# A change to a kernel

A Trainium2 kernel in raw Bass. Each change is traced through the code before it is run; then its result is given, and at the end why.

## The inputs

From the reference program:

~~~python
kernel_name = 'mk_prb_d1_jaxref_r8_2dfa84'
_drawn_inputs = setup_inputs
def setup_inputs(seed: int=0):
    np.random.seed(seed)
    _w = jnp.asarray
    def _L0_attn_setup():
        import jax, jax.numpy as jnp
        import numpy as np
        D_INNER, DT_RANK, D_STATE = (256, 64, 16)
        B_SZ, L = (2, 128)
        key = jax.random.key(seed)
        ks = jax.random.split(key, 4)
        x = jax.random.normal(ks[0], (B_SZ, L, D_INNER), dtype=jnp.float32)
        W_xproj = jax.random.normal(ks[1], (DT_RANK + 2 * D_STATE, D_INNER), dtype=jnp.float32) * (1.0 / np.sqrt(D_INNER))
        W_dt = jax.random.normal(ks[2], (D_INNER, DT_RANK), dtype=jnp.float32) * (1.0 / np.sqrt(DT_RANK))
        b_dt = jax.random.normal(ks[3], (D_INNER,), dtype=jnp.float32) * 0.01
        A_log = jnp.log(jnp.broadcast_to(jnp.arange(1, D_STATE + 1, dtype=jnp.float32), (D_INNER, D_STATE)))
        D = jnp.ones((D_INNER,), dtype=jnp.float32)
        return {'x': x, 'W_xproj': W_xproj, 'W_dt': W_dt, 'b_dt': b_dt, 'A_log': A_log, 'D': D}
    _L0_attn_in = _L0_attn_setup()
    def _L0_ffn_setup():
        import jax, jax.numpy as jnp
        import numpy as np
        B, S, H = (2, 128, 256)
        E, K = (8, 2)
        F = 176
        FS = 704
        NORM_TOPK = False
        def _swiglu(x, wg, wu, wd):
            return jax.nn.silu(x @ wg) * (x @ wu) @ wd
        key = jax.random.key(seed)
        ks = jax.random.split(key, 9)
        s = 0.02
        return {'hidden_states': jax.random.normal(ks[0], (B, S, H), dtype=jnp.float32), 'Wr': jax.random.normal(ks[1], (H, E), dtype=jnp.float32) * s, 'Wg': jax.random.normal(ks[2], (E, H, F), dtype=jnp.float32) * s, 'Wu': jax.random.normal(ks[3], (E, H, F), dtype=jnp.float32) * s, 'Wd': jax.random.normal(ks[4], (E, F, H), dtype=jnp.float32) * s, 'Sg': jax.random.normal(ks[5], (H, FS), dtype=jnp.float32) * s, 'Su': jax.random.normal(ks[6], (H, FS), dtype=jnp.float32) * s, 'Sd': jax.random.normal(ks[7], (FS, H), dtype=jnp.float32) * s, 'Wsg': jax.random.normal(ks[8], (H, 1), dtype=jnp.float32) * s}
    _L0_ffn_in = _L0_ffn_setup()
    _d = {'L0_attn_x': _L0_attn_in['x'], 'L0_attn_W_xproj': _L0_attn_in['W_xproj'], 'L0_attn_W_dt': _L0_attn_in['W_dt'], 'L0_attn_b_dt': _L0_attn_in['b_dt'], 'L0_attn_A_log': _L0_attn_in['A_log'], 'L0_attn_D': _L0_attn_in['D'], 'L0_ffn_Wr': _L0_ffn_in['Wr'], 'L0_ffn_Wg': _L0_ffn_in['Wg'], 'L0_ffn_Wu': _L0_ffn_in['Wu'], 'L0_ffn_Wd': _L0_ffn_in['Wd'], 'L0_ffn_Sg': _L0_ffn_in['Sg'], 'L0_ffn_Su': _L0_ffn_in['Su'], 'L0_ffn_Sd': _L0_ffn_in['Sd'], 'L0_ffn_Wsg': _L0_ffn_in['Wsg']}
    _x0 = _d['L0_attn_x']
    _d['L0_attn_x'] = jax.random.normal(jax.random.fold_in(jax.random.key(seed), 1), (2, 512, 256), dtype=_x0.dtype)
    del _x0
    return _d
def setup_inputs(seed=0):
    import zlib
    import numpy as np
    out = dict(_drawn_inputs(seed))
    spreads = {'L0_attn_D': (1.0, 0.6)}
    factors = {'L0_attn_b_dt': 36.513,
     'L0_ffn_Wr': 8.0,
     'L0_ffn_Wg': 8.0,
     'L0_ffn_Wu': 8.0,
     'L0_ffn_Wd': 8.0,
     'L0_ffn_Sg': 8.0,
     'L0_ffn_Su': 8.0,
     'L0_ffn_Sd': 8.0,
     'L0_ffn_Wsg': 8.0}
    for name, (base, spread) in spreads.items():
        noise = np.random.default_rng([zlib.crc32(name.encode()), seed]).standard_normal(out[name].shape)
        drawn = base * np.exp(spread * noise) if base else spread * noise
        out[name] = jnp.asarray(drawn.astype(out[name].dtype))
    for name, factor in factors.items():
        out[name] = (out[name] * factor).astype(out[name].dtype)
    return out
~~~

## The kernel

This version passes the check below. Parts that the changes do not touch are left out, as marked.

~~~python
from contextlib import ExitStack
import concourse.bass as bass
from concourse import mybir
ALU = mybir.AluOpType
ACT = mybir.ActivationFunctionType
AX = mybir.AxisListType
F32 = mybir.dt.float32
F32R = mybir.dt.float32r
BF16 = mybir.dt.bfloat16
P = 128
NB = 2
L = 512
H = 256
KC = H // P
TB = L // P
NT = NB * TB
R = 64
N = 16
# ... lines 19 to 21 left out
F = FS + E * FE
TAIL = F - N * P
TOPK = 2
EPS = 1e-5
# ... lines 26 to 31 stand in the diff
    with ctx:
        def sb(name, shape, dt=F32):
            return ctx.enter_context(nc.sbuf_tensor(name, shape, dt))
        def sem(name):
            return ctx.enter_context(nc.semaphore(name))
        def sems(name, n):
            return [sem(f"{name}{k}") for k in range(n)]
        ps = ctx.enter_context(nc.psum_tensor("ps", [P, 8, 512], F32))
        xt = sb("xt", [P, NT, H])
        xn = sb("xn", [P, NT, H])
        yacc = sb("yacc", [P, NT, H])
        xnT = sb("xnT", [P, KC, NB * L])
        xh = sb("xh", [P, KC, NB * L], F32R)
        xl = sb("xl", [P, KC, NB * L], F32R)
        delta = sb("delta", [P, KC, NB * L])
        u = sb("u", [P, KC, NB * L])
        soft = sb("soft", [P, KC, NB * L])
        dtr = sb("dtr", [R, NB, L])
        wsm_s = sb("wsm_s", [P, KC, SM])
        wdel_s = sb("wdel_s", [P, KC, R])
# ... lines 52 to 59 stand in the diff
        sel = sb("sel", [SK, N * P + F], BF16)
# ... lines 61 to 67 stand in the diff
        sm = sb("sm", [P, NT, SM])
        rmx = sb("rmx", [P, NT])
        lg = sb("lg", [P, NT, E + 1])
# ... lines 71 to 76 left out
        zt = sb("zt", [P, NT, PARTS, STP])
        raw = sb("raw", [SK, NB, 2, L])
        stack = sb("stack", [SK, NB, 2, L], BF16)
        mid = sb("mid", [SK, L], BF16)
        rest = sb("rest", [SK, L])
        bb = sb("bb", [P, 2, L])
        bx = sb("bx", [P, 2, KC, L])
        h = sb("h", [P, 2, KC, L])
        th = sb("th", [P, 2, L])
        us = sb("us", [P, 2, L])
        cb = sb("cb", [P, 2, L])
        ag = sb("ag", [P, 2, L])
        hid = sb("hid", [P, 2, L])
        wg_r = sb("wg_r", [P, 2, 2, KC, P])
        wg_h = sb("wg_h", [P, 2, 2, KC, P], F32R)
        wg_l = sb("wg_l", [P, 2, 2, KC, P], F32R)
        wd_r = sb("wd_r", [P, 2, H])
        x_in = sems("x_in", NB)
        con_in, wsm_in, wdel_in, wb_in, wdt_in = map(sem, ("con_in", "wsm_in", "wdel_in", "wb_in", "wdt_in"))
        bdt_in, alog_in, dsk_in, sel_in = map(sem, ("bdt_in", "alog_in", "dsk_in", "sel_in"))
        wg_in = sems("wg_in", 2)
        wd_in = sems("wd_in", 2)
        stored = sem("stored")
        dve_chain = sem("dve_chain")
# ... lines 101 to 109 stand in the diff
        xl_ready = sem("xl_ready")
        sm_ps = sem("sm_ps")
        dtr_ps = sem("dtr_ps")
        dtr_ready = sem("dtr_ready")
        rb_ps = sem("rb_ps")
        rb_ready = sem("rb_ready")
        z_ps = sem("z_ps")
        z_abs = sem("z_abs")
        z_pos = sem("z_pos")
# ... lines 119 to 125 stand in the diff
        eg_ready = sem("eg_ready")
        zt_ready = sem("zt_ready")
        zt_ps = sem("zt_ps")
        rc_ready = sem("rc_ready")
        sm_copied = sem("sm_copied")
        stack_b = sem("stack_b")
        stack_c = sem("stack_c")
        b_ps = sem("b_ps")
        b_copied = sem("b_copied")
        bx_ready = sem("bx_ready")
        c_ps = sem("c_ps")
        c_copied = sem("c_copied")
        dA_ready = sem("dA_ready")
        scanned = sem("scanned")
# ... lines 140 to 145 stand in the diff
        tanh_ready = sem("tanh_ready")
        us_ready = sem("us_ready")
        ag_ready = sem("ag_ready")
        q_ready = sem("q_ready")
# ... lines 150 to 156 stand in the diff
            return slice(TB * b, TB * b + TB)
        def tokens(b):
            return slice(L * b, L * b + L)
        def state(b, n0, i):
            return N * b + n0 + 2 * i
        def chunk(b, n0, i):
            return (N + 1) * b + n0 + 2 * i
        def chunk_slot(b, n0):
            return ((N + 1) * b + n0) % 2
        def chunk_use(b, n0, i):
            return ((N + 1) * b + n0) // 2 + i + 1
        def after(b, n0):
# ... lines 169 to 175 stand in the diff
            with eng.Fori(0, N // 2 - 2) as i:
                step(b, 2, i)
                step(b, 3, i)
            for n0 in range(N - 2, N + 1):
                step(b, n0, 0)
                between(b, n0)
        block = ctx.enter_context(nc.Block())
        @block.sync
        def _(sp):
            xv = x.rearrange("(t p) d -> p t d", p=P)
            ov = out.rearrange("(t p) d -> p t d", p=P)
# ... lines 187 to 202 stand in the diff
                    src = wgu[bass.ds(n, 1)].rearrange("a p g k f -> (a p) g k f")
                    sp.dma_start(wg_r[:, slot, :, :, :], src).then_inc(wg_in[slot], 16)
                if not first:
                    sp.wait_ge(down_done, m - 1)
                if n0 == N:
                    sp.dma_start(wd_r[0:TAIL, slot, :], wd[N * P:F, :]).then_inc(wd_in[slot], 16)
                else:
                    sp.dma_start(wd_r[:, slot, :], wd[bass.ds(n * P, P), :]).then_inc(wd_in[slot], 16)
            def store(b):
                for k in range(2):
                    t = slice(TB * b + 2 * k, TB * b + 2 * k + 2)
# ... lines 214 to 325 stand in the diff
                act.wait_ge(z_abs, KC * (b + 1))
                act.activation(c, c, ACT.Exp, scale=-1.0).then_inc(act_chain, 1)
            def soft_log(b):
                c = soft[:, :, tokens(b)]
                act.wait_ge(act_chain, b + 1)
                act.activation(c, c, ACT.Ln, bias=1.0).then_inc(soft_ready, 1)
# ... lines 332 to 366 stand in the diff
                    act.wait_ge(delta_ready, b + 1)
                if b == 0 and n0 == 0:
                    act.wait_ge(A_ready, 1)
                else:
                    act.wait_ge(scanned, KC * (s - 1) + kc + 1)
                n = n0 + 2 * i
                act.activation(ps[:, DA + kc, :], delta[:, kc, tokens(b)], ACT.Exp,
                               scale=A[:, bass.ds(kc * N + n, 1)]).then_inc(dA_ready, 1)
# ... lines 375 to 412 stand in the diff
        def _(dve):
            chain = [0]
            def link(ins):
                chain[0] += 1
# ... lines 417 to 422 stand in the diff
                link(last)
# ... lines 424 to 441 stand in the diff
                link(dve.tensor_tensor(rest[:, :], r, s, ALU.subtract))
                link(dve.tensor_copy(mid[:, :], rest[:, :]))
                dve.tensor_copy(s[STP:2 * STP, :], mid[STP:2 * STP, :])
                dve.tensor_tensor(s[2 * STP:SK, :], rest[2 * STP:SK, :], mid[2 * STP:SK, :], ALU.subtract)\
                   .then_inc(done, 1)
                dve.wait_ge(done, b + 1)
# ... lines 448 to 454 stand in the diff
                dve.wait_ge(soft_ready, b + 1)
                dve.wait_ge(z_pos, KC * (b + 1))
                dve.tensor_tensor(delta[:, :, c], delta[:, :, c], soft[:, :, c], ALU.add).then_inc(delta_ready, 1)
            def logits(b):
                t = tiles(b)
                dve.wait_ge(sm_ps, TB * (b + 1))
                dve.tensor_copy(sm[:, t, :], ps[:, SMALL[b], 0:TB * SMP]
                                .rearrange("p (t c) -> p t c", c=SMP)[:, :, 0:SM]).then_inc(sm_copied, 1)
                dve.wait_ge(sm_copied, b + 1)
# ... lines 464 to 466 left out
                dve.tensor_scalar(lg[:, t, E], sm[:, t, SM_G], -1.0, 80.0, ALU.mult, ALU.min).then_inc(lg_ready, 1)
# ... lines 468 to 488 left out
            def low_w(b, n0, i):
                m, slot = chunk(b, n0, i), chunk_slot(b, n0)
                w = slice(0, rows_of(n0))
# ... lines 492 to 556 stand in the diff
                for k in range(2):
                    t = slice(TB * b + 2 * k, TB * b + 2 * k + 2)
                    dve.tensor_tensor(yacc[:, t, :], yacc[:, t, :], acc[:, 2 * k:2 * k + 2, :], ALU.add)\
                       .then_inc(y_final, 1)
            def step(b, n0, i):
# ... lines 562 to 584 stand in the diff
        @block.tensor
# ... lines 586 to 611 stand in the diff
                    t = TB * b + j
                    for kc in range(KC):
                        last = pe.matmul(ps[:, SMALL[b], SMP * j:SMP * j + SM], xnT[:, kc, t * P:(t + 1) * P],
                                         wsm_s[:, kc, :], start=kc == 0, stop=kc == KC - 1)
                    last.then_inc(sm_ps, 1)
            def turn_weights(b, bank):
                pe.wait_ge(zt_ready, b + 1)
                for j in range(TB):
                    last = pe.transpose(ps[0:SK, bank, j * P:(j + 1) * P],
# ... lines 621 to 643 stand in the diff
                s, slot = state(b, n0, i), n0 % 2
# ... lines 645 to 647 left out
                else:
                    pe.wait_ge(y_added, s)
# ... lines 650 to 652 left out
                last.then_inc(hT_ready, 1)
            def project(b, n0, which):
                slot = chunk_slot(b, n0)
                bank, done = ((GB, g_ready), (UB, u_ready))[which]
                c = tokens(b)
                for kc in range(KC):
                    for k, (w, xs) in enumerate(((wg_h, xh), (wg_h, xl), (wg_l, xh))):
# ... lines 660 to 727 stand in the diff
def kernel(L0_attn_x, L0_attn_W_xproj, L0_attn_W_dt, L0_attn_b_dt, L0_attn_A_log, L0_attn_D, L0_ffn_Wr,
# ... lines 729 to 733 left out
    def f(a):
        return np.asarray(a)
# ... lines 736 to 744 left out
    selectors = (np.arange(SK)[:, None] % STP == picked[None, :]).astype(ml_dtypes.bfloat16)
    arrays = {
# ... lines 747 to 751 left out
        "wdel": wx[:R].T.reshape(KC, P, R).transpose(1, 0, 2),
        "wb": np.tile(wx[R:], (PARTS, 1)).T.reshape(KC, P, SK).transpose(1, 0, 2),
# ... lines 754 to 760 stand in the diff
    arrays = {k: np.ascontiguousarray(v) for k, v in arrays.items()}
# ... lines 762 to 768 left out
~~~

## The check

Each version is built for the chip and then run in the instruction-level simulator with its race detector on. The run must end, and the outputs must be finite and agree with the reference within bounds. A version can fail by a data race, a semaphore race, a deadlock, NaN or inf, wrong values, a read of memory that it has not written, or a refusal by the build. The simulator fills memory that was never written with NaN and refuses most reads of bytes that still belong to an earlier tile. The race detector takes semaphore waits and drains, with what follows from them, as order. Queue order serves between TensorE's matmuls and transposes, except in the row-tile case below; on another engine it does not order a compute instruction's write after an earlier compute instruction's read, whatever the distance. It also counts as data races, when nothing orders them, two engines on one PSUM bank and 32-partition quadrant, reads included; two matmuls from different row tiles of one tiling mode into one bank and quadrant; and two Pool instructions in which different Q7 cores both read or both write the same 16 partitions, the cores being counted from each operand's start partition. A wait on an engine's compute instruction covers its earlier compute instructions. Most reads of SBUF or PSUM bytes last written under another tensor's name are refused, padding included.

## Change 1, to the kernel above

~~~diff
--- before.py
+++ after.py
@@ -26,6 +26,7 @@
 SM_R, SM_G, SM_C, SM, SMP = 0, E, E + 1, E + 1 + N, 32
 PARTS, STP = 3, 32
 SK = PARTS * STP
+WARM = 16
 DA, HT, GB, UB, ACC = 0, 2, 4, 5, 6
 def build(nc, x, wgu, wgu_tail, wd, wsm, wdel, wb, wdt, bdt, alog, dskip, consts, selectors, out):
     ctx = ExitStack()
@@ -52,8 +53,10 @@
         wb_s = sb("wb_s", [P, KC, SK])
         wdt_s = sb("wdt_s", [R, KC, P])
         bdt_s = sb("bdt_s", [P, KC])
+        dsk_s = sb("dsk_s", [P, KC])
         A = sb("A", [P, KC * N])
-        dsk = sb("dsk", [P, H])
+        dd = sb("dd", [P, KC, P])
+        warm = sb("warm", [P, L], BF16)
         con = sb("con", [P, P + E * E])
         ident = con[:, 0:P]
         lower = con[:, P:P + E * E].rearrange("p (a b) -> p a b", a=E)
@@ -61,7 +64,7 @@
         stats = sb("stats", [P, NT, 6])
         mv = sb("mv", [P, NT, 2])
         ve = sb("ve", [P, NT])
-        sd = sb("sd", [P, NT])
+        ln_v = sb("ln_v", [P, TB])
         rs = sb("rs", [P, NT])
         rt = sb("rt", [P, NT])
         nm = sb("nm", [P, NT])
@@ -101,9 +104,11 @@
         act_chain = sem("act_chain")
         pool_chain = sem("pool_chain")
         ve_ready = sem("ve_ready")
-        sd_ready = sem("sd_ready")
+        root_ready = sem("root_ready")
+        lnv_ready = sem("lnv_ready")
         nm_ready = sem("nm_ready")
-        xn_ready = sems("xn_ready", NB)
+        xn_dve = sem("xn_dve")
+        xn_act = sem("xn_act")
         xnT_ps = sem("xnT_ps")
         xnT_ready = sems("xnT_ready", KC)
         xh_ready = sem("xh_ready")
@@ -119,7 +124,9 @@
         soft_ready = sem("soft_ready")
         delta_ready = sem("delta_ready")
         u_written = sems("u_written", NB)
-        yinit_ready = sem("yinit_ready")
+        dd_ready = sem("dd_ready")
+        warm_ready = sem("warm_ready")
+        zt_zero = sem("zt_zero")
         A_exp = sem("A_exp")
         A_ready = sem("A_ready")
         lg_ready = sem("lg_ready")
@@ -140,6 +147,7 @@
         hT_ready = sem("hT_ready")
         y_added = sem("y_added")
         wh_ready = sem("wh_ready")
+        wl_first = sems("wl_first", 2)
         wl_ready = sem("wl_ready")
         g_ready = sem("g_ready")
         u_ready = sem("u_ready")
@@ -150,7 +158,8 @@
         hid_ready = sem("hid_ready")
         down_done = sem("down_done")
         y_final = sem("y_final")
-        SMALL = (UB, ACC + 1)
+        TURNED, FULL = (0, HT), (0, HT)
+        LOW, SMALL, RAWB = (GB, HT), (UB, ACC + 1), (ACC, ACC)
         hT = ps[:, HT:HT + 2, :].rearrange("p a (j d) -> p (a j) d", d=H)
         acc = ps[:, ACC:ACC + 2, :].rearrange("p a (j d) -> p (a j) d", d=H)
         def tiles(b):
@@ -169,7 +178,7 @@
             return (b, n0 + 1) if n0 < N else (b + 1, 0)
         def rows_of(n0):
             return P if n0 < N else TAIL
-        def steps(eng, b, step, between):
+        def steps(eng, b, step, between=lambda b, n0: None):
             for n0 in range(2):
                 step(b, n0, 0)
                 between(b, n0)
@@ -187,16 +196,17 @@
             sp.dma_start(xt[:, tiles(0), :], xv[:, tiles(0), :]).then_inc(x_in[0], 16)
             sp.dma_start(con[:, :], consts).then_inc(con_in, 16)
             sp.dma_start(wdel_s[:, :, :], wdel).then_inc(wdel_in, 16)
-            sp.dma_start(xt[:, tiles(1), :], xv[:, tiles(1), :]).then_inc(x_in[1], 16)
+            sp.dma_start(wsm_s[:, :, :], wsm).then_inc(wsm_in, 16)
             sp.dma_start(wb_s[:, :, :], wb).then_inc(wb_in, 16)
             sp.dma_start(wdt_s[:, :, :], wdt).then_inc(wdt_in, 16)
-            sp.dma_start(wsm_s[:, :, :], wsm).then_inc(wsm_in, 16)
             def load(b, n0, i):
                 m, slot = chunk(b, n0, i), chunk_slot(b, n0)
                 n = n0 + 2 * i
                 first = b == 0 and n0 < 2
-                if not first:
-                    sp.wait_ge(wl_ready, m - 1)
+                if b == 0 and n0 in (2, 3):
+                    sp.wait_ge(wl_first[slot], 1)
+                elif not first:
+                    sp.wait_ge(wl_ready, m - 3)
                 if n0 == N:
                     sp.dma_start(wg_r[:, slot, :, :, 0:TAIL], wgu_tail).then_inc(wg_in[slot], 16)
                 else:
@@ -214,112 +224,113 @@
                     sp.wait_ge(y_final, 2 * b + k + 1)
                     sp.dma_start(ov[:, t, :], yacc[:, t, :]).then_inc(stored, 16)
             for b in range(NB):
-                load(b, 0, 0)
-                load(b, 1, 0)
-                with sp.Fori(0, N // 2 - 1) as i:
-                    load(b, 2, i)
-                    load(b, 3, i)
+                for n0 in range(4):
+                    load(b, n0, 0)
+                    if b == 0 and n0 == 0:
+                        sp.dma_start(xt[:, tiles(1), :], xv[:, tiles(1), :]).then_inc(x_in[1], 16)
+                with sp.Fori(0, N // 2 - 2) as i:
+                    load(b, 4, i)
+                    load(b, 5, i)
                 load(b, N, 0)
             for b in range(NB):
                 store(b)
             sp.wait_ge(stored, 16 * 2 * NB)
         @block.gpsimd
         def _(pool):
-            chain = [0]
-            def link(ins):
-                chain[0] += 1
-                ins.then_inc(pool_chain, 1)
-                pool.wait_ge(pool_chain, chain[0])
-            def start_y(b):
-                t = tiles(b)
-                for s in xn_ready if b else xn_ready[:1]:
-                    pool.wait_ge(s, TB)
-                link(pool.tensor_tensor(yacc[:, t, :], xn[:, t, :], dsk[:, None, :].to_broadcast([P, TB, H]),
-                                        ALU.mult))
-                pool.tensor_tensor(yacc[:, t, :], yacc[:, t, :], xt[:, t, :], ALU.add).then_inc(yinit_ready, 1)
             def low_x(b):
                 c = tokens(b)
                 pool.wait_ge(xh_ready, b + 1)
                 pool.tensor_tensor(xl[:, :, c], xnT[:, :, c], xh[:, :, c].bitcast(F32), ALU.subtract)\
                     .then_inc(xl_ready, 1)
-            pool.wait_ge(dsk_in, 16)
-            start_y(0)
-            low_x(0)
-            start_y(1)
-            low_x(1)
+            def low_w(n0):
+                pool.wait_ge(wh_ready, n0 + 1)
+                pool.tensor_tensor(wg_l[:, n0, :, :, :], wg_r[:, n0, :, :, :],
+                                   wg_h[:, n0, :, :, :].bitcast(F32), ALU.subtract).then_inc(wl_first[n0], 1)
+            def drift(b):
+                c = tokens(b)
+                pool.wait_ge(delta_ready, b + 1)
+                pool.tensor_tensor(u[:, :, c], delta[:, :, c], xnT[:, :, c], ALU.mult).then_inc(u_written[b], 1)
             def drive(b, n0, i):
                 s = state(b, n0, i)
                 slot = n0 % 2
                 pool.wait_ge(b_copied, s + 1)
-                if b == 0 and n0 < 2:
-                    pool.wait_ge(u_written[0], 1)
-                else:
+                if not (b == 0 and n0 < 2):
                     pool.wait_ge(scanned, KC * (s - 1))
-                if b and n0 == 0:
+                if n0 == 0:
                     pool.wait_ge(u_written[b], 1)
                 bs = bb[:, slot, :]
                 pool.tensor_tensor(bx[:, slot, :, :], u[:, :, tokens(b)],
                                    bs[:, None, :].to_broadcast([P, KC, L]), ALU.mult).then_inc(bx_ready, 1)
-            def hidden(b, n0, i):
-                m, slot = chunk(b, n0, i), chunk_slot(b, n0)
-                r = slice(0, rows_of(n0))
+            def weigh(b, n0, i):
+                m, slot, r = chunk(b, n0, i), chunk_slot(b, n0), rows_of(n0)
                 pool.wait_ge(us_ready, m + 1)
                 pool.wait_ge(c_copied, m + 1)
-                pool.tensor_tensor(us[r, slot, :], us[r, slot, :], cb[r, slot, :], ALU.mult).then_inc(q_ready, 1)
+                pool.tensor_tensor(us[0:r, slot, :], us[0:r, slot, :], cb[0:r, slot, :], ALU.mult)\
+                    .then_inc(q_ready, 1)
+            def hidden(b, n0, i):
+                m, slot, r = chunk(b, n0, i), chunk_slot(b, n0), rows_of(n0)
                 pool.wait_ge(q_ready, m + 1)
                 pool.wait_ge(ag_ready, m + 1)
-                if not (b == 0 and n0 == 0):
+                if not (b == 0 and n0 < 2):
                     pool.wait_ge(down_done, m - 1)
-                pool.tensor_tensor(hid[r, slot, :], ag[r, slot, :], us[r, slot, :], ALU.mult).then_inc(hid_ready, 1)
+                pool.tensor_tensor(hid[0:r, slot, :], ag[0:r, slot, :], us[0:r, slot, :], ALU.mult)\
+                    .then_inc(hid_ready, 1)
             def step(b, n0, i):
                 nb, nn = after(b, n0)
+                weigh(b, n0, i)
                 if nn < N and nb < NB:
                     drive(nb, nn, i)
                 hidden(b, n0, i)
             def between(b, n0):
-                if b + 1 < NB and n0 == N - 1:
-                    c = tokens(b + 1)
-                    pool.wait_ge(delta_ready, b + 2)
-                    pool.tensor_tensor(u[:, :, c], delta[:, :, c], xnT[:, :, c], ALU.mult)\
-                        .then_inc(u_written[b + 1], 1)
+                if b + 1 < NB and n0 == N - 2:
+                    drift(b + 1)
+            pool.memset(warm[:, :], 0.0).then_inc(warm_ready, 1)
+            pool.memset(zt[:, :, :, :], 0.0).then_inc(zt_zero, 1)
+            low_w(0)
+            low_w(1)
+            low_x(0)
+            drift(0)
             drive(0, 0, 0)
+            low_x(1)
             for b in range(NB):
                 steps(pool, b, step, between)
         @block.scalar
         def _(act):
+            act.dma_start(A[:, :], alog).then_inc(alog_in, 16)
             act.dma_start(bdt_s[:, :], bdt).then_inc(bdt_in, 16)
-            act.dma_start(A[:, :], alog).then_inc(alog_in, 16)
-            act.dma_start(dsk[:, :], dskip[None, :].to_broadcast([P, H])).then_inc(dsk_in, 16)
-            for b in range(NB):
-                act.wait_ge(ve_ready, b + 1)
-                act.activation(sd[:, tiles(b)], ve[:, tiles(b)], ACT.Sqrt).then_inc(sd_ready, 1)
-            act.dma_start(sel[:, :], selectors).then_inc(sel_in, 16)
-            act.wait_ge(alog_in, 16)
-            act.activation(A[:, :], A[:, :], ACT.Exp).then_inc(A_exp, 1)
+            act.dma_start(dsk_s[:, :], dskip).then_inc(dsk_in, 16)
+            def normalise(b):
+                act.wait_ge(nm_ready, b + 1)
+                for t in range(TB * b + 2, TB * b + 4):
+                    act.activation(xn[:, t, :], xt[:, t, :], ACT.Identity, bias=nm[:, t:t + 1], scale=rs[:, t:t + 1])\
+                       .then_inc(xn_act, 1)
             def turned_x(b):
                 act.wait_ge(xnT_ps, b + 1)
-                act.activation(xnT[:, 1, tokens(b)], ps[:, 2 * b + 1, :], ACT.Copy).then_inc(xnT_ready[1], 1)
+                act.activation(xnT[:, 1, tokens(b)], ps[:, TURNED[b] + 1, :], ACT.Copy).then_inc(xnT_ready[1], 1)
             def low_rank(b):
                 act.wait_ge(dtr_ps, b + 1)
-                act.activation(dtr[:, b, :], ps[0:R, 4 + b, :], ACT.Copy).then_inc(dtr_ready, 1)
+                act.activation(dtr[:, b, :], ps[0:R, LOW[b], :], ACT.Copy).then_inc(dtr_ready, 1)
             def high_x(b):
                 for kc in range(KC):
                     act.wait_ge(xnT_ready[kc], b + 1)
                 act.activation(xh[:, :, tokens(b)], xnT[:, :, tokens(b)], ACT.Copy).then_inc(xh_ready, 1)
             def raw_b(b):
                 act.wait_ge(rb_ps, b + 1)
-                act.activation(raw[:, b, 0, :], ps[0:SK, ACC + b, :], ACT.Copy).then_inc(rb_ready, 1)
+                act.activation(raw[:, b, 0, :], ps[0:SK, RAWB[b], :], ACT.Copy).then_inc(rb_ready, 1)
+            def raw_c(b, bank):
+                act.wait_ge(zt_ps, b + 1)
+                act.activation(raw[:, b, 1, :], ps[0:SK, bank, :], ACT.Copy).then_inc(rc_ready, 1)
             def high_w(b, n0, i):
                 m, slot = chunk(b, n0, i), chunk_slot(b, n0)
                 w = slice(0, rows_of(n0))
                 act.wait_ge(wg_in[slot], 16 * chunk_use(b, n0, i))
                 if not (b == 0 and n0 < 2):
-                    act.wait_ge(u_ready, m - 1)
+                    act.wait_ge(g_ready, m - 1)
                 act.activation(wg_h[:, slot, :, :, w], wg_r[:, slot, :, :, w], ACT.Copy).then_inc(wh_ready, 1)
             def soft_abs(b):
                 act.wait_ge(z_ps, b + 1)
                 for kc in range(KC):
-                    act.activation(soft[:, kc, tokens(b)], ps[:, 2 * b + kc, :], ACT.Abs,
+                    act.activation(soft[:, kc, tokens(b)], ps[:, FULL[b] + kc, :], ACT.Abs,
                                    bias=bdt_s[:, kc:kc + 1]).then_inc(z_abs, 1)
             def soft_exp(b):
                 c = soft[:, :, tokens(b)]
@@ -332,35 +343,12 @@
             def router_exp(b):
                 act.wait_ge(lg_ready, b + 1)
                 act.activation(eg[:, tiles(b), :], lg[:, tiles(b), :], ACT.Exp).then_inc(eg_ready, 1)
-            turned_x(0)
-            high_x(0)
-            low_rank(0)
-            raw_b(0)
-            act.wait_ge(nm_ready, 1)
-            for t in range(TB, NT):
-                act.activation(xn[:, t, :], xt[:, t, :], ACT.Identity, bias=nm[:, t:t + 1], scale=rs[:, t:t + 1])\
-                   .then_inc(xn_ready[1], 1)
-            act.wait_ge(bdt_in, 16)
-            soft_abs(0)
-            soft_exp(0)
-            soft_log(0)
-            turned_x(1)
-            high_w(0, 0, 0)
-            high_x(1)
-            low_rank(1)
-            raw_b(1)
-            soft_abs(1)
-            soft_exp(1)
-            router_exp(0)
-            high_w(0, 1, 0)
-            act.wait_ge(zt_ps, 1)
-            act.activation(raw[:, 0, 1, :], ps[0:SK, ACC, :], ACT.Copy).then_inc(rc_ready, 1)
             def b_copy(b, n0, i):
                 s = state(b, n0, i)
                 act.wait_ge(b_ps, s + 1)
-                if not (b == 0 and n0 == 0):
+                if not (b == 0 and n0 < 2):
                     act.wait_ge(bx_ready, s - 1)
-                act.activation(bb[:, n0 % 2, :], ps[:, GB, :], ACT.Copy).then_inc(b_copied, 1)
+                act.activation(bb[:, n0 % 2, :], ps[:, UB, :], ACT.Copy).then_inc(b_copied, 1)
             def decay(b, n0, i, kc):
                 s = state(b, n0, i)
                 if n0 == 0:
@@ -375,38 +363,82 @@
             def c_copy(b, n0, i):
                 m, slot, r = chunk(b, n0, i), chunk_slot(b, n0), rows_of(n0)
                 act.wait_ge(c_ps, m + 1)
-                if not (b == 0 and n0 == 0):
+                if not (b == 0 and n0 < 2):
                     act.wait_ge(q_ready, m - 1)
                 act.activation(cb[0:r, slot, :], ps[0:r, UB, :], ACT.Copy).then_inc(c_copied, 1)
-            def gate_up(b, n0, i):
+            def halve_up(b, n0, i):
+                m, slot, r = chunk(b, n0, i), chunk_slot(b, n0), rows_of(n0)
+                act.wait_ge(u_ready, m + 1)
+                if not (b == 0 and n0 < 2):
+                    act.wait_ge(hid_ready, m - 1)
+                act.activation(us[0:r, slot, :], ps[0:r, UB, :], ACT.Copy, scale=0.5).then_inc(us_ready, 1)
+            def tanh(b, n0, i):
                 m, slot, r = chunk(b, n0, i), chunk_slot(b, n0), rows_of(n0)
                 act.wait_ge(g_ready, m + 1)
-                if not (b == 0 and n0 == 0):
+                if not (b == 0 and n0 < 2):
                     act.wait_ge(ag_ready, m - 1)
                 act.activation(th[0:r, slot, :], ps[0:r, GB, :], ACT.Tanh, scale=0.5).then_inc(tanh_ready, 1)
-                act.wait_ge(u_ready, m + 1)
-                if not (b == 0 and n0 == 0):
-                    act.wait_ge(hid_ready, m - 1)
-                act.activation(us[0:r, slot, :], ps[0:r, UB, :], ACT.Copy, scale=0.5).then_inc(us_ready, 1)
             def step(b, n0, i):
                 nb, nn = after(b, n0)
-                if nn < N and nb < NB:
+                scans = nn < N and nb < NB
+                if b == 0 and n0 == 0:
                     b_copy(nb, nn, i)
-                if n0 < N:
+                    c_copy(b, n0, i)
                     for kc in range(KC):
-                        decay(b, n0, i, kc)
-                c_copy(b, n0, i)
-                if nb < NB and not (b == 0 and n0 == 0):
+                        decay(nb, nn, i, kc)
+                    c_copy(nb, nn, i)
+                    return
+                if nb < NB:
                     high_w(nb, nn, i)
-                gate_up(b, n0, i)
+                halve_up(b, n0, i)
+                if scans:
+                    decay(nb, nn, i, 0)
+                tanh(b, n0, i)
+                if scans:
+                    b_copy(nb, nn, i)
+                    decay(nb, nn, i, 1)
+                if nb < NB:
+                    c_copy(nb, nn, i)
             def between(b, n0):
-                if b + 1 < NB and n0 == 0:
+                if b + 1 < NB and n0 == 1:
                     router_exp(b + 1)
                 if b + 1 < NB and n0 == N - 2:
                     soft_log(b + 1)
-                    act.wait_ge(zt_ps, b + 2)
-                    act.activation(raw[:, b + 1, 1, :], ps[0:SK, UB, :], ACT.Copy).then_inc(rc_ready, 1)
+                    raw_c(b + 1, GB)
+            act.wait_ge(ve_ready, 1)
+            act.activation(rs[:, tiles(0)], ve[:, tiles(0)], ACT.Sqrt).then_inc(root_ready, 1)
+            high_w(0, 0, 0)
+            normalise(0)
+            act.wait_ge(alog_in, 16)
+            act.activation(A[:, :], A[:, :], ACT.Exp).then_inc(A_exp, 1)
+            turned_x(0)
+            high_x(0)
+            low_rank(0)
+            raw_b(0)
+            act.dma_start(sel[:, :], selectors).then_inc(sel_in, 16)
+            act.wait_ge(bdt_in, 16)
+            router_exp(0)
+            soft_abs(0)
+            soft_exp(0)
+            high_w(0, 1, 0)
+            act.wait_ge(ve_ready, 2)
+            act.activation(ln_v[:, :], ve[:, tiles(1)], ACT.Ln).then_inc(lnv_ready, 1)
+            soft_log(0)
+            act.wait_ge(lnv_ready, 1)
+            act.activation(rs[:, tiles(1)], ln_v[:, :], ACT.Exp, scale=-0.5).then_inc(root_ready, 1)
+            normalise(1)
+            halve_up(0, 0, 0)
+            tanh(0, 0, 0)
             b_copy(0, 0, 0)
+            for kc in range(KC):
+                decay(0, 0, 0, kc)
+            turned_x(1)
+            high_x(1)
+            low_rank(1)
+            raw_b(1)
+            soft_abs(1)
+            soft_exp(1)
+            raw_c(0, ACC)
             for b in range(NB):
                 steps(act, b, step, between)
         @block.vector
@@ -417,6 +449,7 @@
                 ins.then_inc(dve_chain, 1)
                 dve.wait_ge(dve_chain, chain[0])
             def moments(b):
+                t = tiles(b)
                 dve.wait_ge(x_in[b], 16)
                 for k in range(TB * b, TB * b + TB):
                     last = dve.bn_stats(stats[:, k, :], xt[:, k, :])
@@ -424,18 +457,25 @@
                 for k in range(TB * b, TB * b + TB):
                     last = dve.bn_aggr(mv[:, k, :], stats[:, k, :])
                 link(last)
-                dve.tensor_scalar(ve[:, tiles(b)], mv[:, tiles(b), 1], EPS, None, ALU.add).then_inc(ve_ready, 1)
+                dve.tensor_scalar(ve[:, t], mv[:, t, 1], EPS, None, ALU.add).then_inc(ve_ready, 1)
             def roots(b):
                 t = tiles(b)
-                dve.wait_ge(sd_ready, b + 1)
-                link(dve.reciprocal(rs[:, t], sd[:, t]))
+                dve.wait_ge(root_ready, b + 1)
+                if b == 0:
+                    link(dve.reciprocal(rs[:, t], rs[:, t]))
                 link(dve.tensor_tensor(rt[:, t], rs[:, t], rs[:, t], ALU.mult))
                 link(dve.tensor_tensor(rt[:, t], rt[:, t], ve[:, t], ALU.mult))
                 link(dve.tensor_scalar(rt[:, t], rt[:, t], -0.5, 1.5, ALU.mult, ALU.add))
                 link(dve.tensor_tensor(rs[:, t], rs[:, t], rt[:, t], ALU.mult))
+                dve.scalar_tensor_tensor(nm[:, t], mv[:, t, 0], -1.0, rs[:, t], ALU.mult, ALU.mult)\
+                   .then_inc(nm_ready, 1)
+            def normalise(b):
+                for k in range(TB * b, TB * b + 2):
+                    dve.tensor_scalar(xn[:, k, :], xt[:, k, :], mv[:, k, 0:1], rs[:, k:k + 1],
+                                      ALU.subtract, ALU.mult).then_inc(xn_dve, 1)
             def turned_x(b):
                 dve.wait_ge(xnT_ps, b + 1)
-                dve.tensor_copy(xnT[:, 0, tokens(b)], ps[:, 2 * b, :]).then_inc(xnT_ready[0], 1)
+                dve.tensor_copy(xnT[:, 0, tokens(b)], ps[:, TURNED[b], :]).then_inc(xnT_ready[0], 1)
             def cut(b, which, done):
                 r, s = raw[:, b, which, :], stack[:, b, which, :]
                 link(dve.tensor_copy(s, r))
@@ -448,7 +488,7 @@
             def positive(b):
                 for kc in range(KC):
                     dve.wait_ge(z_abs, KC * b + kc + 1)
-                    dve.tensor_scalar(delta[:, kc, tokens(b)], ps[:, 2 * b + kc, :], bdt_s[:, kc:kc + 1], 0.0,
+                    dve.tensor_scalar(delta[:, kc, tokens(b)], ps[:, FULL[b] + kc, :], bdt_s[:, kc:kc + 1], 0.0,
                                       ALU.add, ALU.max).then_inc(z_pos, 1)
             def make_delta(b):
                 c = tokens(b)
@@ -492,65 +532,34 @@
                 dve.wait_ge(wh_ready, m + 1)
                 dve.tensor_tensor(wg_l[:, slot, :, :, w], wg_r[:, slot, :, :, w],
                                   wg_h[:, slot, :, :, w].bitcast(F32), ALU.subtract).then_inc(wl_ready, 1)
-            link(dve.memset(zt[:, :, :, :], 0.0))
-            moments(0)
-            roots(0)
-            for k in range(TB):
-                dve.tensor_scalar(xn[:, k, :], xt[:, k, :], mv[:, k, 0:1], rs[:, k:k + 1],
-                                  ALU.subtract, ALU.mult).then_inc(xn_ready[0], 1)
-            moments(1)
-            turned_x(0)
-            roots(1)
-            dve.scalar_tensor_tensor(nm[:, tiles(1)], mv[:, tiles(1), 0], -1.0, rs[:, tiles(1)],
-                                     ALU.mult, ALU.mult).then_inc(nm_ready, 1)
-            dve.wait_ge(A_exp, 1)
-            dve.tensor_scalar(A[:, :], A[:, :], -1.0, None, ALU.mult).then_inc(A_ready, 1)
-            dve.wait_ge(rb_ready, 1)
-            cut(0, 0, stack_b)
-            dve.wait_ge(bdt_in, 16)
-            positive(0)
-            turned_x(1)
-            make_delta(0)
-            dve.wait_ge(delta_ready, 1)
-            dve.tensor_tensor(u[:, :, tokens(0)], delta[:, :, tokens(0)], xnT[:, :, tokens(0)], ALU.mult)\
-               .then_inc(u_written[0], 1)
-            low_w(0, 0, 0)
-            logits(0)
-            logits(1)
-            positive(1)
-            route(0)
-            low_w(0, 1, 0)
-            dve.wait_ge(rc_ready, 1)
-            cut(0, 1, stack_c)
-            def add_y(b, n0, i):
-                s = state(b, n0, i)
-                n = n0 + 2 * i
-                dve.wait_ge(hT_ready, s + 1)
-                if n0 == 0:
-                    dve.wait_ge(yinit_ready, b + 1)
-                if not (b == 0 and n0 == 0):
-                    dve.wait_ge(y_added, s)
-                for j in range(TB):
-                    t = TB * b + j
-                    last = dve.scalar_tensor_tensor(yacc[:, t, :], hT[:, j, :], sm[:, t, bass.ds(SM_C + n, 1)],
-                                                    yacc[:, t, :], ALU.mult, ALU.add)
-                last.then_inc(y_added, 1)
-            def silu(b, n0, i):
-                m, slot, r = chunk(b, n0, i), chunk_slot(b, n0), rows_of(n0)
-                dve.wait_ge(tanh_ready, m + 1)
-                if not (b == 0 and n0 == 0):
-                    dve.wait_ge(hid_ready, m - 1)
-                dve.scalar_tensor_tensor(ag[0:r, slot, :], th[0:r, slot, :], 1.0, ps[0:r, GB, :],
-                                         ALU.add, ALU.mult).then_inc(ag_ready, 1)
             def scan(b, n0, i):
                 s, slot = state(b, n0, i), n0 % 2
                 dve.wait_ge(bx_ready, s + 1)
-                if not (b == 0 and n0 == 0):
+                if not (b == 0 and n0 < 2):
                     dve.wait_ge(hT_ready, s - 1)
                 for kc in range(KC):
                     dve.wait_ge(dA_ready, KC * s + kc + 1)
                     dve.tensor_tensor_scan(h[:, slot, kc, :], ps[:, DA + kc, :], bx[:, slot, kc, :], 0.0,
                                            ALU.mult, ALU.add).then_inc(scanned, 1)
+            def add_y(b, n0, i):
+                s = state(b, n0, i)
+                n = n0 + 2 * i
+                dve.wait_ge(hT_ready, s + 1)
+                if n0 > 0:
+                    dve.wait_ge(y_added, s)
+                before = xt if n0 == 0 else yacc
+                for j in range(TB):
+                    t = TB * b + j
+                    last = dve.scalar_tensor_tensor(yacc[:, t, :], hT[:, j, :], sm[:, t, bass.ds(SM_C + n, 1)],
+                                                    before[:, t, :], ALU.mult, ALU.add)
+                last.then_inc(y_added, 1)
+            def silu(b, n0, i):
+                m, slot, r = chunk(b, n0, i), chunk_slot(b, n0), rows_of(n0)
+                dve.wait_ge(tanh_ready, m + 1)
+                if not (b == 0 and n0 < 2):
+                    dve.wait_ge(hid_ready, m - 1)
+                dve.scalar_tensor_tensor(ag[0:r, slot, :], th[0:r, slot, :], 1.0, ps[0:r, GB, :],
+                                         ALU.add, ALU.mult).then_inc(ag_ready, 1)
             def finish(b):
                 dve.wait_ge(y_added, N * (b + 1))
                 dve.wait_ge(down_done, (N + 1) * (b + 1))
@@ -562,23 +571,52 @@
                 nb, nn = after(b, n0)
                 if n0 < N:
                     scan(b, n0, i)
+                if b == 0 and n0 == 0:
+                    return
                 if n0 > 0:
                     add_y(b, n0 - 1, i)
-                if nb < NB and not (b == 0 and n0 == 0):
+                if nb < NB:
                     low_w(nb, nn, i)
                 silu(b, n0, i)
             def between(b, n0):
                 if b and n0 == 0:
                     finish(b - 1)
-                if b + 1 < NB and n0 == 1:
-                    route(b + 1)
                 if b + 1 < NB and n0 == N - 2:
                     dve.wait_ge(rb_ready, b + 2)
                     cut(b + 1, 0, stack_b)
+                    route(b + 1)
+                    make_delta(b + 1)
                 if b + 1 < NB and n0 == N - 1:
-                    make_delta(b + 1)
                     dve.wait_ge(rc_ready, b + 2)
                     cut(b + 1, 1, stack_c)
+            moments(0)
+            roots(0)
+            normalise(0)
+            dve.wait_ge(con_in, 16)
+            dve.wait_ge(dsk_in, 16)
+            for kc in range(KC):
+                last = dve.tensor_scalar(dd[:, kc, :], ident, dsk_s[:, kc:kc + 1], None, ALU.mult)
+            last.then_inc(dd_ready, 1)
+            turned_x(0)
+            moments(1)
+            dve.wait_ge(A_exp, 1)
+            dve.tensor_scalar(A[:, :], A[:, :], -1.0, None, ALU.mult).then_inc(A_ready, 1)
+            logits(0)
+            dve.wait_ge(bdt_in, 16)
+            dve.wait_ge(rb_ready, 1)
+            positive(0)
+            cut(0, 0, stack_b)
+            roots(1)
+            normalise(1)
+            dve.wait_ge(zt_zero, 1)
+            make_delta(0)
+            route(0)
+            turned_x(1)
+            silu(0, 0, 0)
+            dve.wait_ge(rc_ready, 1)
+            cut(0, 1, stack_c)
+            logits(1)
+            positive(1)
             for b in range(NB):
                 steps(dve, b, step, between)
             finish(NB - 1)
@@ -586,26 +624,31 @@
         def _(pe):
             def turn_x(b):
                 for j in range(TB):
-                    pe.wait_ge(xn_ready[b], j + 1)
+                    if j < 2:
+                        pe.wait_ge(xn_dve, 2 * b + j + 1)
+                    else:
+                        pe.wait_ge(xn_act, 2 * b + j - 1)
                     for kc in range(KC):
-                        last = pe.transpose(ps[:, 2 * b + kc, j * P:(j + 1) * P],
+                        last = pe.transpose(ps[:, TURNED[b] + kc, j * P:(j + 1) * P],
                                             xn[:, TB * b + j, kc * P:(kc + 1) * P], ident)
                 last.then_inc(xnT_ps, 1)
             def low_rank(b):
                 for kc in range(KC):
                     pe.wait_ge(xnT_ready[kc], b + 1)
-                    last = pe.matmul(ps[0:R, 4 + b, :], wdel_s[:, kc, :], xnT[:, kc, tokens(b)],
+                    last = pe.matmul(ps[0:R, LOW[b], :], wdel_s[:, kc, :], xnT[:, kc, tokens(b)],
                                      start=kc == 0, stop=kc == KC - 1)
                 last.then_inc(dtr_ps, 1)
             def raw_b(b):
+                if b:
+                    pe.wait_ge(rb_ready, b)
                 for kc in range(KC):
-                    last = pe.matmul(ps[0:SK, ACC + b, :], wb_s[:, kc, :], xnT[:, kc, tokens(b)],
+                    last = pe.matmul(ps[0:SK, RAWB[b], :], wb_s[:, kc, :], xnT[:, kc, tokens(b)],
                                      start=kc == 0, stop=kc == KC - 1)
                 last.then_inc(rb_ps, 1)
             def full_rank(b):
                 pe.wait_ge(dtr_ready, b + 1)
                 for kc in range(KC):
-                    last = pe.matmul(ps[:, 2 * b + kc, :], wdt_s[:, kc, :], dtr[:, b, :], start=True, stop=True)
+                    last = pe.matmul(ps[:, FULL[b] + kc, :], wdt_s[:, kc, :], dtr[:, b, :], start=True, stop=True)
                 last.then_inc(z_ps, 1)
             def small(b):
                 for j in range(TB):
@@ -621,23 +664,15 @@
                                         zt[:, TB * b + j, :, :].rearrange("p a c -> p (a c)"), ident)
                 last.then_inc(zt_ps, 1)
             def spread_b(b, n0, i):
-                n, m = n0 + 2 * i, chunk(b, n0, i) - 1
+                n = n0 + 2 * i
                 if n0 == 0:
                     pe.wait_ge(stack_b, b + 1)
-                if b == 0 and n0 == 0:
-                    pe.wait_ge(sel_in, 16)
-                elif b == 0 and n0 == 1:
-                    pe.wait_ge(b_copied, 1)
-                else:
-                    pe.wait_ge(ag_ready, m)
-                pe.matmul(ps[:, GB, :], sel[:, bass.ds(n * P, P)], stack[:, b, 0, :],
+                pe.matmul(ps[:, UB, :], sel[:, bass.ds(n * P, P)], stack[:, b, 0, :],
                           start=True, stop=True).then_inc(b_ps, 1)
             def spread_c(b, n0, i):
-                m, n, r = chunk(b, n0, i), n0 + 2 * i, rows_of(n0)
+                n, r = n0 + 2 * i, rows_of(n0)
                 if n0 == 0:
                     pe.wait_ge(stack_c, b + 1)
-                if not (b == 0 and n0 == 0):
-                    pe.wait_ge(us_ready, m)
                 pe.matmul(ps[0:r, UB, :], sel[:, bass.ds(N * P + n * P, r)], stack[:, b, 1, :],
                           start=True, stop=True).then_inc(c_ps, 1)
             def turn_h(b, n0, i):
@@ -660,68 +695,97 @@
                         last = pe.matmul(ps[:, bank, :], w[:, slot, which, kc, :], xs[:, kc, c],
                                          start=kc == 0 and k == 0, stop=kc == KC - 1 and k == 2)
                 last.then_inc(done, 1)
-            def down(b, n0, i):
-                m, slot, r = chunk(b, n0, i), chunk_slot(b, n0), rows_of(n0)
-                first = n0 == 0
-                pe.wait_ge(hid_ready, m + 1)
-                pe.wait_ge(wd_in[slot], 16 * chunk_use(b, n0, i))
-                if first and b:
+            def skip(b):
+                if b:
                     pe.wait_ge(y_final, 2 * b)
-                if first and not b:
+                else:
+                    pe.wait_ge(dd_ready, 1)
                     pe.wait_ge(rb_ready, NB)
                     pe.wait_ge(rc_ready, 1)
                     pe.wait_ge(sm_copied, NB)
                 for j in range(TB):
+                    for kc in range(KC):
+                        pe.matmul(acc[:, j, kc * P:(kc + 1) * P], xnT[:, kc, (TB * b + j) * P:(TB * b + j + 1) * P],
+                                  dd[:, kc, :], start=kc == 0 and j % 2 == 0, stop=True, skip_group_check=True)
+            def down(b, n0, i):
+                m, slot, r = chunk(b, n0, i), chunk_slot(b, n0), rows_of(n0)
+                pe.wait_ge(hid_ready, m + 1)
+                pe.wait_ge(wd_in[slot], 16 * chunk_use(b, n0, i))
+                for j in range(TB):
                     last = pe.matmul(acc[:, j, :], hid[0:r, slot, j * P:(j + 1) * P], wd_r[0:r, slot, :],
-                                     start=first and j % 2 == 0, stop=True, skip_group_check=True)
+                                     start=False, stop=True, skip_group_check=True)
                 last.then_inc(down_done, 1)
-            def step(b, n0, i):
-                m, s = chunk(b, n0, i), state(b, n0, i)
-                nb, nn = after(b, n0)
-                if nn < N and nb < NB:
-                    spread_b(nb, nn, i)
-                if n0 > 0:
-                    turn_h(b, n0 - 1, i)
-                spread_c(b, n0, i)
-                if nn < N and nb < NB:
-                    pe.wait_ge(b_copied, state(nb, nn, i) + 1)
-                else:
-                    pe.wait_ge(ag_ready, m)
+            def up_gate(b, n0, i):
+                m, slot = chunk(b, n0, i), chunk_slot(b, n0)
                 if n0 == 0:
                     pe.wait_ge(xl_ready, b + 1)
-                pe.wait_ge(wl_ready, m + 1)
+                if b == 0 and n0 < 2:
+                    pe.wait_ge(wl_first[slot], 1)
+                else:
+                    pe.wait_ge(wl_ready, m - 1)
+                project(b, n0, 1)
+                if not (b == 0 and n0 == 0):
+                    pe.wait_ge(ag_ready, m)
                 project(b, n0, 0)
-                if n0 > 0:
-                    down(b, n0 - 1, i)
-                elif b:
-                    down(b - 1, N, 0)
-                pe.wait_ge(c_copied, m + 1)
-                project(b, n0, 1)
+            def step(b, n0, i):
+                m = chunk(b, n0, i)
+                nb, nn = after(b, n0)
+                scans = nn < N and nb < NB
+                if not (b == 0 and n0 == 0):
+                    pe.wait_ge(c_copied, m + 1)
+                    up_gate(b, n0, i)
+                    pe.wait_ge(us_ready, m + 1)
+                    if scans:
+                        spread_b(nb, nn, i)
+                    if n0 > 0:
+                        if b and n0 == 1:
+                            skip(b)
+                        down(b, n0 - 1, i)
+                    else:
+                        down(b - 1, N, 0)
+                    if nb < NB:
+                        if scans:
+                            pe.wait_ge(b_copied, state(nb, nn, i) + 1)
+                        spread_c(nb, nn, i)
+                if n0 < N:
+                    turn_h(b, n0, i)
             def between(b, n0):
                 if b + 1 < NB and n0 == N - 2:
-                    pe.wait_ge(us_ready, chunk(b, n0, 0) + 1)
-                    turn_weights(b + 1, UB)
+                    pe.wait_ge(ag_ready, chunk(b, n0, 0) + 1)
+                    turn_weights(b + 1, GB)
                     pe.wait_ge(rc_ready, b + 2)
+            pe.wait_ge(warm_ready, 1)
+            for k in range(WARM):
+                pe.matmul(ps[:, ACC + 1, :], warm[:, 0:P], warm[:, :], start=True, stop=True)
             pe.wait_ge(con_in, 16)
             turn_x(0)
             pe.wait_ge(wdel_in, 16)
             low_rank(0)
+            pe.wait_ge(wsm_in, 16)
+            small(0)
             pe.wait_ge(wb_in, 16)
             raw_b(0)
             pe.wait_ge(wdt_in, 16)
             full_rank(0)
+            pe.wait_ge(sm_copied, 1)
+            up_gate(0, 0, 0)
             turn_x(1)
+            pe.wait_ge(sel_in, 16)
+            pe.wait_ge(us_ready, 1)
+            spread_b(0, 0, 0)
             low_rank(1)
+            small(1)
             raw_b(1)
-            pe.wait_ge(wsm_in, 16)
-            pe.wait_ge(dtr_ready, 2)
-            small(0)
+            pe.wait_ge(b_copied, 1)
+            spread_b(0, 1, 0)
             full_rank(1)
             pe.wait_ge(rb_ready, 2)
-            small(1)
-            spread_b(0, 0, 0)
-            pe.wait_ge(rb_ready, 1)
             turn_weights(0, ACC)
+            pe.wait_ge(b_copied, 2)
+            spread_c(0, 0, 0)
+            pe.wait_ge(c_copied, 1)
+            spread_c(0, 1, 0)
+            skip(0)
             for b in range(NB):
                 steps(pe, b, step, between)
             down(NB - 1, N, 0)
@@ -754,7 +818,7 @@
         "wdt": f(L0_attn_W_dt).T.reshape(R, KC, P),
         "bdt": f(L0_attn_b_dt).reshape(KC, P).T,
         "alog": f(L0_attn_A_log).reshape(KC, P, N).transpose(1, 0, 2).reshape(P, KC * N),
-        "dskip": f(L0_attn_D),
+        "dskip": f(L0_attn_D).reshape(KC, P).T,
         "consts": consts,
         "selectors": selectors,
     }
~~~

### Trace

1. Hunks in order.
 - `WARM`, `dsk_s`, `dd`, `warm`, `ln_v` are added, and `dsk` and `sd` go.
 - The semaphores `xn_dve`, `xn_act`, `dd_ready`, `warm_ready`, `zt_zero`, `wl_first` and others are new.
 - Banks become TURNED/FULL 0-1 then 2-3, LOW 4 then 2, SMALL 5 then 7, RAWB 6 both times.
 - SP: load order, `wl_ready, m - 3`, loop of 6 trips.
 - Pool: loses `start_y`; gains memsets, `low_w`, `drift`, `weigh`.
 - ACT: root, half of the normalising, reordered steps, b copy from UB.
 - DVE: `dd`, first `add_y` from `xt`, reordered prologue.
 - PE: warm-up, `up_gate`, `skip`, `turn_h` in its own step.
 - Host: `dskip` reshaped to [P, KC].

2. New names and who writes them. `warm` is memset by Pool, and PE waits `warm_ready`. `zt` is memset by Pool, and DVE waits `zt_zero` before `route(0)`. `dd` needs `ident` and `dsk_s`; DVE waits `con_in` and `dsk_in`, and PE waits `dd_ready` in `skip(0)`. `ln_v` is guarded by `lnv_ready`. All operands that Pool touches are in SBUF. `sel_in`, `wsm_in`, `bdt_in`, `alog_in` keep their waits. SBUF growth is about 1 KiB per partition.

3. Normalisation. For batch 0, ACT writes the root into `rs` and DVE takes the reciprocal in place after `root_ready`. For batch 1, `exp(-0.5 ln v)` is already the inverse root, and `if b == 0` skips the reciprocal. The Newton step uses `ve` in both. `nm` follows a linked `rs`, so ACT's `nm_ready` wait covers it. PE at j=0,1 waits `xn_dve` 2b+1, 2b+2; at j=2,3 `xn_act` 2b+1, 2b+2. ACT increments twice a batch, so the counts agree.

4. Prologue banks.
 - Bank 5: `small(0)`, then `up_gate(0,0,0)` after `sm_copied` 1, then `spread_b(0,0)` after `us_ready` 1, `spread_b(0,1)` after `b_copied` 1, `spread_c(0,0)` after `b_copied` 2, `spread_c(0,1)` after `c_copied` 1.
 - Bank 4: `low_rank(0)` is read before `dtr_ready` 1, which `full_rank(0)` waits for before the gate.
 - Banks 2-3: `turn_x(1)` is fresh; `low_rank(1)` into bank 2 waits `xnT_ready[0]` 2, and bank 3 is released by `xnT_ready[1]` 2.
 - Bank 6: `raw_b(1)` waits `rb_ready` 1, `turn_weights` waits 2, `skip(0)` waits `rc_ready` 1.
 - Bank 7: warm matmuls, then `small(1)` on one queue; `skip(0)` waits `sm_copied` 2.
 - Banks 0-1: the first `decay` waits `delta_ready`, after both readers. `turn_h`'s first wait is partly left out; the printed scan follows `positive(1)` on DVE.

5. Can the prologue lock? PE's `up_gate(0,0,0)` wants `xl_ready` 1. Pool gets there after `low_w(1)`, which wants `wh_ready` 2. ACT reaches `high_w(0,1,0)` after `soft_exp(0)`, which wants `z_ps` 1, issued by PE earlier, and `router_exp(0)`, fed by DVE's `logits(0)`. Then DVE `roots(1)` wants `root_ready` 2, which ACT gives after `ve_ready` 2, sent by DVE well before. `turn_x(1)` follows `up_gate`, and DVE's `turned_x(1)` stands after `route(0)`. ACT's `b_copy(0,0,0)` needs `b_ps` 1, after `stack_b` from `cut(0,0)`. Pool's `drive(0,0,0)` needs only `b_copied` 1 and `u_written[0]`. No cycle appears.

6. Weight slots. `wl_ready` now counts from chunk 2. Load m overwrites the raw weights of chunk m-2, whose count is m-3: load 4 waits 1, load 17 waits 14. Loads 2 and 3 use `wl_first`. `up_gate` for chunk m waits m-1, so chunk 2 waits 1. `high_w` now waits `g_ready, m - 1`; gate is projected after up, so it releases both halves of `wg_h` and `wg_l`. SP covers 0-3, then 4-15 in six trips, then N. Chunk 17 waits for use 9 of slot 1, and chunks 1..15 make eight earlier uses.

7. Steady step, chunk 1 then middle m. PE waits `c_copied` m+1 before up on bank 5. ACT copies it, `us_ready` m+1 frees it, `spread_b` fills it, `b_copied` frees it, `spread_c` fills it. With no scan next (n0=15), `us_ready` directly precedes `spread_c`. Bank 4: gate waits `ag_ready` m, which follows tanh and DVE's `silu`. The `n0 < 2` exemptions are slot firsts: for chunk 1, `us`, `ag`, `hid`, `cb` slot 1 are fresh. From chunk 2 each waits for chunk m-2: `hid_ready` m-1, `q_ready` m-1, `ag_ready` m-1.

8. Scan side. `decay(s, kc)` waits `scanned` 2(s-1)+kc+1; `drive` waits 2(s-1), the end of scan s-2. `turn_h` for s waits `y_added` s; DVE's `add_y(s-1)` in step s waits `hT_ready` s, issued in PE's previous step. At s=1, `add_y(0)` stands in DVE step 1, while PE's `turn_h(1)` is last in step 1, so it proceeds. `add_y` with n0=0 reads `xt`, which is loaded, and writes `yacc`, so no initialisation is missed.

9. Does `skip` keep its accumulation? The Trainium skill's PSUM page says `first_mm` clears the bits, not the data, of the whole 2 KiB bank on the quadrants the matmul writes, and later matmuls overwrite where bits are clear. Bank 6 holds j=0,1. Only j=0, kc=0 clears; kc=1 and both blocks of j=1 land on clear bits. `down` then adds everywhere. The product is `xn` times D per column, matching the old `start_y` with `xt` added in `add_y`. For b=1, `skip` in step n0=1 waits `y_final` 2; `down(0,N)` came in step n0=0 and `finish(0)` on DVE follows step (1,0). Order holds.

10. Batch turn at n0=14. ACT's `soft_log(1)` then `raw_c(1, GB)`; DVE does `cut`, `route(1)`, `make_delta(1)`; PE waits `ag_ready` 15, transposes into bank 4 once `zt_ready` 2 comes, and waits `rc_ready` 2. Pool's `drift(1)` waits `delta_ready` 2. DVE's `route(1)` needs `eg_ready` 2 from ACT's between at n0=1, already past. `stack_c` 2 comes at n0=15, before `spread_c(1,0)` in PE's step 16. `drive(1,0)` waits `u_written[1]`. Nothing circles.

11. Weighing: no fault was reached. The riskiest new access is the reuse of bank 5 for up, b and c in every step; it is closed by `pe.wait_ge(us_ready, m + 1)`, the `b_copied` wait and `pe.wait_ge(c_copied, m + 1)`. The left-out first branch of `turn_h` is the remaining uncertainty. The forecast is a pass.

Verdict before the run: it passes the check (chance of passing: 82 in 100).

### Result

The version passed the check.

## Why change 1 passed

A near version deadlocked:

~~~text
DeadlockException: Deadlock detected!
simulate(): machine quiescent with 43 timeline(s) still parked — deadlock:
  core 0 I-1473: parked on SemWait { wait: SyncWait { sync_type: semaphore, id: 152, ant_name: Some("sm_copied"), wait_mode: sem_ge_imm, wait_value: Some(2), wait_reg: None }, receive_overhead_ns: 29 }
  core 0 I-219: parked on SemWait { wait: SyncWait { sync_type: semaphore, id: 159, ant_name: Some("c_copied"), wait_mode: sem_ge_imm, wait_value: Some(1), wait_reg: None }, receive_overhead_ns: 35 }
[cut]
~~~

From that version to this one:

~~~diff
--- before.py
+++ after.py
@@ -582,6 +582,4 @@
                 if b and n0 == 0:
                     finish(b - 1)
-                if b + 1 < NB and n0 == 1:
-                    logits(b + 1)
                 if b + 1 < NB and n0 == N - 2:
                     dve.wait_ge(rb_ready, b + 2)
@@ -618,4 +616,5 @@
             dve.wait_ge(rc_ready, 1)
             cut(0, 1, stack_c)
+            logits(1)
             positive(1)
             for b in range(NB):
@@ -783,9 +782,9 @@
             pe.wait_ge(rb_ready, 2)
             turn_weights(0, ACC)
-            skip(0)
             pe.wait_ge(b_copied, 2)
             spread_c(0, 0, 0)
             pe.wait_ge(c_copied, 1)
             spread_c(0, 1, 0)
+            skip(0)
             for b in range(NB):
                 steps(pe, b, step, between)
~~~

The easiest place to break was the order of `logits(1)` on DVE against `skip(0)` on PE. `skip(0)` writes banks 6 and 7, so it holds `pe.wait_ge(sm_copied, NB)`, and the second `sm_copied` comes only from `logits(1)`. Here `logits(1)` stands before `positive(1)`, ahead of `steps(dve, ...)`. Its `sm_ps` count of 8 comes from `small(1)`, which PE issues earlier, so nothing it needs lies behind `skip(0)`.

In the near version `logits(b + 1)` stood after DVE's `step(0, 1, 0)`. PE stopped in `skip(0)`, matching `sm_copied` 2 in the message, before `spread_c(0, 0, 0)`. The `c_copied` 1 wait is likely Pool's `weigh(0, 0, 0)`. Behind it `drive(0, 1, 0)` gives no `bx_ready` 2, so DVE cannot finish `scan(0, 1, 0)` and never reaches `logits(1)`.

By the code, moving only `skip(0)` later would leave a cycle: DVE's `add_y(0, 0, 0)` wants `hT_ready` 1, and `turn_h(0, 0, 0)` still follows `skip(0)` (not run). The `logits(1)` move alone opens the cycle (not run). The rule is from the code: a wait must not need an increment that its own queue blocks.

On a chip. No chip run of this version is shown, and a pass in the simulator leaves that open.

The trace in hindsight. The forecast was right, but no step traced the order that decides the case. Step 4 gives "`skip(0)` waits `sm_copied` 2" as bank protection, and step 5's "No cycle appears" leaves out `logits(1)` and `skip(0)`.

Step 5, "`soft_exp(0)`, which wants `z_ps` 1": `soft_exp(0)` waits `z_abs` 2; `z_ps` 1 is the wait of `soft_abs(0)`. Step 7, "`us_ready` directly precedes `spread_c`": at n0=15 `down` with its `hid_ready` and `wd_in` waits stands between.

Step 4 rested on the left-out first branch of `turn_h`, as step 11 says; the pass settles that doubt for the simulator.

To carry over. When a prologue copy such as `logits(1)` or its waiter such as `skip(0)` is moved into or across a step loop, follow each earlier wait on the producing queue and check that none needs work queued behind the waiter.
